# A change to a kernel

A Trainium2 kernel in Tile. Each change is traced through the code before it is run; then its result is given, and at the end why.

## The inputs

From the reference program:

~~~python
kernel_name = 'mk_conv_seq_d1_conv_nchw512_3e84c6'
def setup_inputs(seed: int = 0):
    np.random.seed(seed)
    _w = jnp.asarray
    def _rec_inputs():
        import jax
        import jax.numpy as jnp
        _gk = jax.random.key(seed)
        x = -0.0001732 + 1 * jax.random.normal(jax.random.fold_in(_gk, 1), (4, 512, 48, 48), jnp.float32)
        return x
    x = _rec_inputs()
    def _L0_conv_setup():
        import math
        import jax, jax.numpy as jnp
        import numpy as np
        EPS = 1e-05
        NUM_GROUPS = 32
        def _group_norm(x, scale, bias):
            b, c, h, w = x.shape
            xr = x.reshape(b, NUM_GROUPS, c // NUM_GROUPS, h, w)
            mean = xr.mean(axis=(2, 3, 4), keepdims=True)
            var = xr.var(axis=(2, 3, 4), keepdims=True)
            xn = ((xr - mean) * jax.lax.rsqrt(var + EPS)).reshape(b, c, h, w)
            return xn * scale[None, :, None, None] + bias[None, :, None, None]
        key = jax.random.key(seed)
        ks = jax.random.split(key, 4)
        B, C, H, W = (4, 512, 48, 48)
        return {'x': jax.random.normal(ks[0], (B, C, H, W), dtype=jnp.float32), 'gn_scale': jnp.ones((C,), dtype=jnp.float32), 'gn_bias': jnp.zeros((C,), dtype=jnp.float32), 'qkv_w': jax.random.normal(ks[1], (3 * C, C), dtype=jnp.float32) * (1.0 / math.sqrt(C)), 'qkv_b': jnp.zeros((3 * C,), dtype=jnp.float32), 'proj_w': jax.random.normal(ks[2], (C, C), dtype=jnp.float32) * (1.0 / math.sqrt(C)), 'proj_b': jnp.zeros((C,), dtype=jnp.float32), 'num_heads': 8}
    _L0_conv_all = _L0_conv_setup()
    _L0_conv_in = {k: v for k, v in _L0_conv_all.items() if k in ('gn_scale', 'gn_bias', 'qkv_w', 'qkv_b', 'proj_w', 'proj_b', )}
    del _L0_conv_all
    return {
        "x": x,
        "L0_conv_gn_scale": _L0_conv_in["gn_scale"],
        "L0_conv_gn_bias": _L0_conv_in["gn_bias"],
        "L0_conv_qkv_w": _L0_conv_in["qkv_w"],
        "L0_conv_qkv_b": _L0_conv_in["qkv_b"],
        "L0_conv_proj_w": _L0_conv_in["proj_w"],
        "L0_conv_proj_b": _L0_conv_in["proj_b"],
    }
~~~

## The kernel

This version passes the check below. Parts that the changes do not touch are left out, as marked.

~~~python
import math
from collections import deque
from contextlib import ExitStack
import numpy as np
import concourse.bass as bass
import concourse.tile as tile
from concourse import mybir
from concourse._compat import with_exitstack
from concourse.masks import make_identity
F32 = mybir.dt.float32
F32R = mybir.dt.float32r
F16 = mybir.dt.float16
I32 = mybir.dt.int32
AF = mybir.ActivationFunctionType
ALU = mybir.AluOpType
AX = mybir.AxisListType
PSUM = bass.MemoryType.PSUM
DRAM = bass.MemoryType.DRAM
B, C, T = 4, 512, 48 * 48
HEADS, D = 8, 64
GROUP = C // 32
EPS = 1e-5
P = 128
NC = C // P
NPAIR = HEADS // 2
NG = B * NPAIR
NT = T // P
SCALE = float(np.float16(1.0 / math.sqrt(math.sqrt(D))))
BURST = 3
BEHIND = 2
LAG = 2
GTB = 384
GNB = T // GTB
GTPB = GTB // P
QB = 512
QBLOCKS = [(o, min(QB, T - o)) for o in range(0, T, QB)]
NQ = len(QBLOCKS)
SUM_MIN, SUM_MAX = 256.0, 60000.0
# ... lines 39 to 50 left out
):
    nc = tc.nc
    const = ctx.enter_context(tc.tile_pool(name="const", bufs=1))
    xpool = ctx.enter_context(tc.tile_pool(name="xpool", bufs=2))
    blkp = ctx.enter_context(tc.tile_pool(name="blkp", bufs=2))
    apool = ctx.enter_context(tc.tile_pool(name="apool", bufs=5))
    ppool = ctx.enter_context(tc.tile_pool(name="ppool", bufs=4))
    work = ctx.enter_context(tc.tile_pool(name="work", bufs=2))
    ps_s = ctx.enter_context(tc.tile_pool(name="ps_s", bufs=2, space=PSUM))
    ps_av = ctx.enter_context(tc.tile_pool(name="ps_av", bufs=1, space=PSUM))
    ps_m = ctx.enter_context(tc.tile_pool(name="ps_m", bufs=2, space=PSUM))
    ps_w = ctx.enter_context(tc.tile_pool(name="ps_w", bufs=1, space=PSUM))
    def load_x(b):
        chunks = []
        for c in range(NC):
            t = xpool.tile([P, T], F32, tag=f"x{c}", name=f"x_{b}_{c}")
            for h in range(2):
                cols = bass.ts(h, T // 2)
                nc.sync.dma_start(t[:, cols], x[b, bass.ts(c, P), cols])
            chunks.append(t)
        return chunks
    xs = {0: load_x(0)}
    gsc = const.tile([P, NC], F32, name="gsc")
    gbi = const.tile([P, NC], F32, name="gbi")
    bqkv = const.tile([P, 3 * NC], F32, name="bqkv")
    bproj = const.tile([P, NC], F32, name="bproj")
    wqkv = const.tile([P, NC, 3 * C], F32, name="wqkv")
    wproj = const.tile([P, NC, C], F32, name="wproj")
# ... lines 79 to 88 left out
    ident = const.tile([P, P], F16, name="ident")
    make_identity(nc, ident)
    gmat = const.tile([P, P // GROUP, GROUP], F32, name="gmat")
# ... lines 92 to 103 left out
    mhalf = const.tile([P, NC], F32, name="mhalf")
    nc.gpsimd.memset(mhalf, -0.5)
    bqk = const.tile([P, 2 * NC], F32, name="bqk")
    nc.vector.tensor_scalar(bqk, bqkv[:, : 2 * NC], SCALE, None, ALU.mult)
    kq = []
    for s in range(2):
        ke = const.tile([P, T], F16, name=f"ke{s}")
        ko = const.tile([P, T], F16, name=f"ko{s}")
        qe = const.tile([P, T], F16, name=f"qe{s}")
        qo = const.tile([P, T], F16, name=f"qo{s}")
        vv = const.tile([P, NT, 2, D + 1], F16, name=f"vv{s}")
# ... lines 115 to 120 left out
    sums = []
    for s in range(2):
        t = const.tile([P, GTB], F32, name=f"sums{s}")
# ... lines 124 to 126 left out
    def norm_items(b):
        mv = work.tile([P, NC, 2], F32, tag="mv", name=f"mv_{b}")
        items = []
        def chunk(c):
            st = work.tile([P, GNB, 6], F32, tag="st", name=f"st_{b}_{c}")
            for j in range(GNB):
                nc.vector.bn_stats(st[:, j, :], xs[b][c][:, bass.ts(j, GTB)])
            nc.vector.bn_aggr(mv[:, c, :], st.rearrange("p j s -> p (j s)"))
        def finish():
            pm = ps_w.tile([P, NC], F32, tag="pw", name=f"gmean_{b}")
            nc.tensor.matmul(pm, gmat2, mv[:, :, 0], start=True, stop=True)
            mean = work.tile([P, NC], F32, tag="gmean", name=f"mean_{b}")
            nc.vector.tensor_copy(mean, pm)
            dev = work.tile([P, NC], F32, tag="gdev", name=f"dev_{b}")
            nc.vector.tensor_tensor(dev, mv[:, :, 0], mean, ALU.subtract)
            dev2 = work.tile([P, NC], F32, tag="gdev2", name=f"dev2_{b}")
            nc.vector.tensor_tensor(dev2, dev, dev, ALU.mult)
            var = work.tile([P, NC], F32, tag="gvar", name=f"var_{b}")
            nc.vector.tensor_tensor(var, mv[:, :, 1], dev2, ALU.add)
            pv = ps_w.tile([P, NC], F32, tag="pw", name=f"gvar_{b}")
            nc.tensor.matmul(pv, gmat2, var, start=True, stop=True)
            veps = work.tile([P, NC], F32, tag="veps", name=f"veps_{b}")
            nc.vector.tensor_scalar(veps, pv, EPS, None, ALU.add)
            rstd = work.tile([P, NC], F32, tag="rstd", name=f"rstd_{b}")
            nc.gpsimd.tensor_tensor(rstd, veps, mhalf, ALU.pow)
            ga = work.tile([P, NC], F32, tag="ga", name=f"ga_{b}")
            nc.vector.tensor_tensor(ga, rstd, gsc, ALU.mult)
            mga = work.tile([P, NC], F32, tag="mga", name=f"mga_{b}")
            nc.vector.tensor_tensor(mga, mean, ga, ALU.mult)
            gb = work.tile([P, NC], F32, tag="gb", name=f"gb_{b}")
# ... lines 157 to 162 left out
    def pair_items(g):
# ... lines 164 to 167 left out
        def load_hn(key, j):
            t = blkp.tile([P, NC, GTB], F32, tag="blk", name=f"hn_{g}_{key}")
# ... lines 170 to 180 left out
        def mm(part, key, c, name):
            if c == 0:
                pw[name] = ps_w.tile([P, GTB], F32, tag="pw", name=f"{name}_{g}")
            o = part * C + pr * P
            nc.tensor.matmul(
                pw[name],
                wqkv[:, c, o : o + P],
                hn[key][:, c, :],
                start=(c == 0),
                stop=(c == NC - 1),
            )
        def project(part, key, name, done):
            for c in range(NC):
                def one(c=c):
                    mm(part, key, c, name)
                    if c == NC - 1:
                        done(pw[name])
                items.append((0.64, one))
        def put_qk(part, j, even, odd):
            def done(ps):
                col = part * NPAIR + pr
                for lo, t in ((0, even), (D, odd)):
                    nc.scalar.activation(
                        t[lo : lo + D, bass.ts(j, GTB)],
                        ps[lo : lo + D, :],
                        AF.Identity,
                        bias=bqk[lo : lo + D, col : col + 1],
                        scale=SCALE,
                    )
            return done
        def put_v(j):
            def done(ps):
                vt = work.tile([P, GTB], F16, tag="vt", name=f"vt_{g}_{j}")
                col = 2 * NPAIR + pr
                nc.scalar.activation(vt, ps, AF.Identity, bias=bqkv[:, col : col + 1])
                pt = ps_w.tile([P, GTPB, 2, D], F16, tag="pw", name=f"vtr_{g}_{j}")
                for i in range(GTPB):
                    nc.tensor.transpose(
                        pt[:, i, :, :].rearrange("p h d -> p (h d)"),
                        vt[:, bass.ts(i, P)],
                        ident,
                    )
                nc.vector.tensor_copy(vv[:, bass.ts(j, GTPB), :, 0:D], pt)
            return done
        def max_tile(j, i, s, mx):
            t0 = (j * GTPB + i) * P
            for h, (q, k) in enumerate(((qe, ke), (qo, ko))):
                lo = h * D
                pm = ps_m.tile([P, GTB], F32, tag="pm", name=f"pm_{g}_{j}_{i}_{s}_{h}")
# ... lines 230 to 237 left out
        def put_max(j, mx):
            nm = work.tile([P, 2, GTPB], F32, tag="nm", name=f"nm_{g}_{j}")
            nc.vector.tensor_reduce(nm, mx, AX.X, ALU.max, negate=True)
            hl = work.tile([P, 2, GTPB, 2], F16, tag="hl", name=f"hl_{g}_{j}")
            nc.vector.tensor_copy(hl[:, :, :, 0], nm)
            nc.vector.tensor_tensor(hl[:, :, :, 1], nm, hl[:, :, :, 0], ALU.subtract)
            pt = ps_w.tile([P, GTB], F32, tag="pw", name=f"mt_{g}_{j}")
# ... lines 245 to 257 left out
        for j in range(GNB):
# ... lines 259 to 262 left out
            def new_mx(j=j, mx=mx):
                mx[0] = work.tile([P, 2, GTPB, GNB], F32, tag="mx", name=f"mx_{g}_{j}")
# ... lines 265 to 273 left out
    atts = {}
    def proj_items(b, j):
        cols = bass.ts(j, GTB)
        at, pw = {}, {}
        def load():
            at[0] = blkp.tile([P, NC, GTB], F32, tag="blk", name=f"a32_{b}_{j}")
            for c in range(NC):
                nc.gpsimd.tensor_copy(at[0][:, c, :], atts[b * NPAIR + c][:, cols])
        def one(o, c):
            if c == 0:
                pw[o] = ps_w.tile([P, GTB], F32, tag="pw", name=f"pr_{b}_{j}_{o}")
# ... lines 285 to 302 left out
    def attend(g, items):
        ke, ko, qe, qo, vv = kq[g % 2]
        heads = ((ke, qe, D + 2), (ko, qo, P))
        att = apool.tile([P, T], F16, tag="att", name=f"att_{g}")
        atts[g] = att
# ... lines 308 to 310 left out
        pt, av, avs = {}, {}, {}
        def scores(k):
            j, h, s = steps[k]
            kk, qq, rows = heads[h]
            ps = ps_s.tile([P, 2, 512], F32, tag="ps", name=f"ps_{g}_{k}")
# ... lines 316 to 323 left out
            pt[k] = ppool.tile([P, 2, GTB], F16, tag="p", name=f"p_{g}_{k}")
            nc.scalar.activation(pt[k], ps[:, :, :GTB], AF.Exp)
        def values(k):
            j, h, s = steps[k]
            if s == 0:
                av[0] = ps_av.tile([D + 1, GTB], F32, tag="av", name=f"av_{g}_{j}_{h}")
# ... lines 330 to 340 left out
            if h == 0:
                avs[j] = work.tile([P, GTB], F32, tag="avs", bufs=3, name=f"avs_{g}_{j}")
# ... lines 343 to 348 left out
            inv = work.tile([P, GTB], F32, tag="inv", name=f"inv_{g}_{j}")
            nc.vector.reciprocal(inv[0:97, :], sm[0:97, :])
            for jj in (j - 1, j):
                r = 64 * (jj % 2)
                ib = work.tile([P, GTB], F32, tag="ib", name=f"ib_{g}_{jj}")
# ... lines 354 to 373 left out
    def merged(items, at_block):
        found = []
        for it in items:
            if it[0] == "block":
                found += at_block(it[1])
            else:
                found.append(it)
        return found
    nothing = lambda j: []
    for _, run in norm_items(0) + merged(pair_items(0), nothing):
        run()
    last = B * NPAIR - 1
# ... lines 386 to 399 left out
        for _, run in proj_items(B - 1, j):
# ... lines 401 to 414 left out
):
    nc = tc.nc
    const = ctx.enter_context(tc.tile_pool(name="const", bufs=1))
    xpool = ctx.enter_context(tc.tile_pool(name="xpool", bufs=1))
    qkp = ctx.enter_context(tc.tile_pool(name="qkp", bufs=3))
    vpool = ctx.enter_context(tc.tile_pool(name="vpool", bufs=1))
    apool = ctx.enter_context(tc.tile_pool(name="apool", bufs=8))
    ppool = ctx.enter_context(tc.tile_pool(name="ppool", bufs=3))
    work = ctx.enter_context(tc.tile_pool(name="work", bufs=2))
    small = ctx.enter_context(tc.tile_pool(name="small", bufs=2))
    dram = ctx.enter_context(tc.tile_pool(name="dram", bufs=4, space=DRAM))
    ps_s = ctx.enter_context(tc.tile_pool(name="ps_s", bufs=3, space=PSUM))
    ps_av = ctx.enter_context(tc.tile_pool(name="ps_av", bufs=1, space=PSUM))
    ps_w = ctx.enter_context(tc.tile_pool(name="ps_w", bufs=1, space=PSUM))
    hn = {}
    def load_x(b, j, c, engine):
        o, n = QBLOCKS[j]
        t = xpool.tile([P, n], F32, tag=f"x{c}_{j}", name=f"x_{b}_{c}_{j}")
        engine.dma_start(t, x[b, bass.ts(c, P), o : o + n])
        hn[b, c, j] = t
    def load_block(b, j):
        for c in range(NC):
            load_x(b, j, c, nc.sync)
    gsc = const.tile([P, NC], F32, name="gsc")
    gbi = const.tile([P, NC], F32, name="gbi")
    bqkv = const.tile([P, 3 * NC], F32, name="bqkv")
    bproj = const.tile([P, NC], F32, name="bproj")
    wqkv = const.tile([P, NC, 3 * C], F32, name="wqkv")
    nc.gpsimd.dma_start(gsc, gn_scale)
    nc.gpsimd.dma_start(gbi, gn_bias)
    nc.gpsimd.dma_start(bqkv, qkv_b)
    nc.gpsimd.dma_start(bproj, proj_b)
    bv = const.tile([P, C], F32, name="bv")
    brow = dram.tile([1, C], F32, tag="brow", bufs=1, name="brow")
    nc.gpsimd.dma_start(
        brow.rearrange("a (n p) -> a n p", p=P),
        qkv_b[:, 2 * NC :].rearrange("p n -> n p").unsqueeze(0),
    )
    nc.gpsimd.dma_start(bv, brow.to_broadcast((P, C)))
    def load_w(part, cols, engine):
        cols = slice(part * C + cols.start, part * C + cols.stop)
        engine.dma_start(
            wqkv[:, :, cols], qkv_wT[:, cols].rearrange("(c p) o -> p c o", p=P)
        )
    load_w(1, slice(0, P), nc.scalar)
    for c in range(NC):
        for j in range(NQ):
            load_x(0, j, c, nc.scalar if c == 0 and j % 2 else nc.sync)
        if c == 0:
            load_w(0, slice(0, P), nc.scalar)
    load_w(1, slice(P, C), nc.sync)
    load_w(0, slice(P, C), nc.sync)
    load_w(2, slice(0, C), nc.sync)
    whi = const.tile([P, NC, C], F32R, name="whi")
    wlo = const.tile([P, NC, C], F32R, name="wlo")
    wproj = {}
    def load_wproj(c):
        wproj[c] = work.tile([P, C], F32, tag="res", bufs=3, name=f"wproj_{c}")
        nc.sync.dma_start(wproj[c], proj_wT[bass.ts(c, P), :])
    def split_wproj(c):
        w = wproj.pop(c)
        nc.vector.tensor_copy(whi[:, c, :], w)
        nc.vector.tensor_tensor(
            wlo[:, c, :], w, whi[:, c, :].bitcast(F32), ALU.subtract
        )
    gmat = const.tile([P, P // GROUP, GROUP], F32, name="gmat")
# ... lines 481 to 492 left out
    mhalf = const.tile([P, NC], F32, name="mhalf")
    nc.gpsimd.memset(mhalf, -0.5)
    ones = const.tile([P, 1], F32, name="ones")
    nc.gpsimd.memset(ones, 1.0)
    ones16 = const.tile([P, D], F16, name="ones16")
    nc.gpsimd.memset(ones16, 1.0)
    fine = const.tile([P, 2, QB // P], F32, name="fine")
    nc.gpsimd.memset(fine, 1.0)
    alone = [True]
    def chain_bank(name):
        if alone[0]:
            return ps_s.tile([P, 2, QB], F32, tag="ps", name=name)[:, 0, :]
        return ps_w.tile([P, QB], F32, tag="pw", name=name)
    stat, coef = {}, {}
    ALL = range(NC)
    def stats(b, j, c):
        if b not in stat:
            stat[b] = (
                small.tile([P, NC, NQ, 6], F32, tag="st", bufs=1, name=f"st_{b}"),
                small.tile([P, NC, 2], F32, tag="mv", name=f"mv_{b}"),
            )
        nc.vector.bn_stats(stat[b][0][:, c, j, :], hn[b, c, j])
    def aggregate(b, chunks=ALL):
        st, mv = stat[b]
        for c in chunks:
            nc.vector.bn_aggr(mv[:, c, :], st[:, c].rearrange("p j s -> p (j s)"))
    def columns(b, chunks, *names):
        for n in names:
            if (n, b) not in coef:
                coef[n, b] = small.tile([P, NC], F32, tag=n, name=f"{n}_{b}")
        return [coef[n, b][:, chunks[0] : chunks[-1] + 1] for n in names]
    def group_mean(b, bank, chunks=ALL):
        mv = stat[b][1][:, chunks[0] : chunks[-1] + 1]
        pm = bank[:, : len(chunks)]
        mean, dev, dev2, var = columns(b, chunks, "gmean", "gdev", "gdev2", "gvar")
        nc.tensor.matmul(pm, gmat2, mv[:, :, 0], start=True, stop=True)
        nc.vector.tensor_copy(mean, pm)
        nc.vector.tensor_tensor(dev, mv[:, :, 0], mean, ALU.subtract)
        nc.vector.tensor_tensor(dev2, dev, dev, ALU.mult)
        nc.vector.tensor_tensor(var, mv[:, :, 1], dev2, ALU.add)
    def group_rstd(b, bank, chunks=ALL):
        pv = bank[:, : len(chunks)]
        veps, rstd, var = columns(b, chunks, "veps", "rstd", "gvar")
        nc.tensor.matmul(pv, gmat2, var, start=True, stop=True)
        nc.vector.tensor_scalar(veps, pv, EPS, None, ALU.add)
        nc.gpsimd.tensor_tensor(rstd, veps, mhalf[:, : len(chunks)], ALU.pow)
    def coefficients(b, chunks=ALL):
        cs = slice(chunks[0], chunks[-1] + 1)
        ga, mga, gb, rstd, mean = columns(
            b, chunks, "ga", "mga", "gb", "rstd", "gmean"
        )
        nc.vector.tensor_tensor(ga, rstd, gsc[:, cs], ALU.mult)
        nc.vector.tensor_tensor(mga, mean, ga, ALU.mult)
        nc.vector.tensor_tensor(gb, gbi[:, cs], mga, ALU.subtract)
    def norm(b, j, c):
        t = hn[b, c, j]
        ga, gb = columns(b, (c,), "ga", "gb")
        nc.vector.tensor_scalar(t, t, ga, gb, ALU.mult, ALU.add)
    def norm_chunk(b, c):
        ga, gb = columns(b, (c,), "ga", "gb")
        for j in range(NQ):
            t = hn[b, c, j]
            nc.scalar.activation(t, t, AF.Identity, bias=gb, scale=ga)
    def piece(us, run, first=False, last=False, when=None):
        return [us, run, first, last, when, 0, NG]
    def chain_pieces(us, one, steps):
        def run(chunks):
            for c in chunks:
                one(c)
        return [
            piece(us * len(chunks), lambda chunks=chunks: run(chunks), i == 0, last)
            for i, chunks in enumerate(steps)
            for last in (i == len(steps) - 1,)
        ]
    HALVES = (range(NC // 2), range(NC // 2, NC))
    WHOLE = (range(NC),)
    qk = {}
    def qk_steps(g, part, j, bank=None):
# ... lines 571 to 573 left out
        def one(c):
            if g not in qk:
                qk[g] = [
                    qkp.tile([P, T], F16, tag=a, name=f"{a}_{g}") for a in ("q", "k")
# ... lines 578 to 600 left out
    def qk_chain(g, part, j):
        n = QBLOCKS[j][1]
        steps = qk_steps(g, part, j)
        return chain_pieces(n / 600.0, steps, HALVES if n == QB else WHOLE)
    vv = {}
    def v_chain(b, half, i):
        cols = bass.ts(half, C // 2)
        pw = {}
        def one(a):
            if a == 0:
                if i == 0:
                    vv[b, half] = vpool.tile(
                        [P, NT, C // 2], F16, tag=f"v{half}", name=f"v{half}_{b}"
                    )
                pw[0] = chain_bank(f"pv_{b}_{half}_{i}").rearrange(
                    "p (a n) -> p a n", a=2
                )
            at = (i + a) * P % QB
            for c in range(NC):
                for lo in (0, D):
                    nc.tensor.matmul(
                        pw[0][lo : lo + D, a, :],
                        hn[b, c, i * P // QB][:, at + lo : at + lo + D],
                        wqkv[:, c, 2 * C + half * C // 2 :][:, : C // 2],
                        start=(c == 0),
                        stop=(c == NC - 1),
                    )
            if a == 1:
                nc.vector.tensor_tensor(
                    vv[b, half][:, i : i + 2, :],
                    pw[0],
                    bv[:, cols].unsqueeze(1).to_broadcast((P, 2, C // 2)),
                    ALU.add,
                )
        return chain_pieces(1.72, one, (range(1), range(1, 2)))
    atts, res, at32 = {}, {}, {}
    def residual(b, j, m):
        o, n = QBLOCKS[j]
        if at_end(b, j):
            tag = f"x{m}_{j - NQ + 2}"
            xt = xpool.tile([P, QB], F32, tag=tag, name=f"r_{b}_{j}_{m}")[:, :n]
        else:
            xt = work.tile([P, QB], F32, tag="res", bufs=3, name=f"r_{b}_{j}_{m}")
            xt = xt[:, :n]
        nc.sync.dma_start(xt, x[b, bass.ts(m, P), o : o + n])
        res[b, j, m] = xt
    def at_end(b, j):
        return b == B - 1 and j >= NQ - 2
    def att32(b, j, pairs=range(NC)):
        o, n = QBLOCKS[j]
        if (b, j) not in at32:
            if at_end(b, j):
                at32[b, j] = [
                    xpool.tile([P, n], F32R, tag=f"x{c}_{j}", name=f"a32_{b}_{j}_{c}")
                    for c in range(NC)
                ]
            else:
                t = work.tile(
                    [P, NC, QB], F32R, tag="a32", bufs=1, name=f"a32_{b}_{j}"
                )
                at32[b, j] = [t[:, c, :n] for c in range(NC)]
        for c in pairs:
            engine = nc.vector if direct(b * NPAIR + c, j) else nc.gpsimd
            engine.tensor_copy(at32[b, j][c], atts[b * NPAIR + c][:, o : o + n])
    def proj_chain(b, j, m, ps):
        n = QBLOCKS[j][1]
        for c in range(NC):
            for i, w in enumerate((whi, wlo)):
                nc.tensor.matmul(
                    ps[:, :n],
                    w[:, c, bass.ts(m, P)],
                    at32[b, j][c],
                    start=(c == 0 and i == 0),
                    stop=(c == NC - 1 and i == 1),
                )
    def proj_end(b, j, m, ps):
        o, n = QBLOCKS[j]
        xt = res.pop((b, j, m))
        nc.vector.scalar_tensor_tensor(
            xt, ps[:, :n], bproj[:, m : m + 1], xt, ALU.add, ALU.add
        )
        nc.sync.dma_start(out[b, bass.ts(m, P), o : o + n], xt)
    def proj_pieces(b, j):
        n = QBLOCKS[j][1]
        def run(chunk):
            bank = chain_bank(f"pr_{b}_{j}_{chunk[0]}")
            places = [bank[:, i * n : (i + 1) * n] for i in range(len(chunk))]
            for m, ps in zip(chunk, places):
                proj_chain(b, j, m, ps)
            for m, ps in zip(chunk, places):
                proj_end(b, j, m, ps)
        def ahead(k):
            if k < NQ * NC and not at_end(b, k // NC):
                residual(b, k // NC, k % NC)
        convert = [
            piece(0.0, lambda: att32(b, j, (NC - 1,) if at_end(b, j) else range(NC)))
        ]
        chains = []
        per = QB // n
        for m in range(0, NC, per):
            chunk = range(m, m + per)
            loads = [j * NC + i + 2 for i in chunk]
            if (j, m) == (0, 0):
                loads = [0, 1] + loads
            chains.append(
                [piece(0.0, lambda i=i: ahead(i)) for i in loads]
                + [piece(QB / 290.0, lambda chunk=chunk: run(chunk), True, True)]
            )
        return convert, chains
    av, acc, pts, avx, sums, rowd = {}, {}, {}, {}, {}, {}
    stream = []
    for g in range(NG):
        for j, (o, n) in enumerate(QBLOCKS):
            count = NT * n // QB // BURST
            stream += [(g, j, k, k == count - 1) for k in range(count)]
    per_pair = len(stream) // NG
    per_batch = per_pair * NPAIR
    def scores(u):
        g, j, k, _ = u
        o, n = QBLOCKS[j]
        per = QB // n
        qt, kt = qk[g]
        pt = ppool.tile([P, BURST, 2, QB], F16, tag="p", name=f"p_{g}_{j}_{k}")
        for r in range(BURST):
            ps = ps_s.tile([P, 2, QB], F32, tag="ps", name=f"ps_{g}_{j}_{k}_{r}")
            for a in range(per):
                i = (k * BURST + r) * per + a
                for h in range(2):
                    rows = slice(h * D, (h + 1) * D)
# ... lines 730 to 737 left out
        pts[u] = pt
    def values(u):
        g, j, k, last = u
        b, pr = divmod(g, NPAIR)
        o, n = QBLOCKS[j]
        per = QB // n
        pt = pts.pop(u)
        if k == 0:
            if j == 0:
                atts[g] = apool.tile([P, T], F16, tag="att", name=f"att_{g}")
            av[0] = ps_av.tile([P, QB], F32, tag="av", name=f"av_{g}_{j}")
        for r in range(BURST):
            for a in range(per):
                i = (k * BURST + r) * per + a
                for h in range(2):
                    lo = h * D
                    nc.tensor.matmul(
                        av[0][lo : lo + D, :n],
                        vv[b, pr // 2][:, i, pr % 2 * P + lo : pr % 2 * P + lo + D],
                        pt[:, r, h, a * n : (a + 1) * n],
# ... lines 758 to 760 left out
        if last:
            avx[g, j] = work.tile([P, QB], F32, tag="avx", name=f"avx_{g}_{j}")
            nc.vector.tensor_copy(avx[g, j][:, :n], av[0][:, :n])
    def direct(g, j):
        return g == NG - 1 and j >= NQ - 2
    def add(u):
        g, j, k, last = u
        pt = pts[u]
        if k == 0:
            acc[g, j] = [pt]
            return
        if last and direct(g, j):
            acc[g, j].append(pt)
            return
        before = acc[g, j][0]
        if k == 1:
            acc[g, j] = [
                work.tile(
                    [P, BURST, 2, QB], F16, tag="acc", bufs=1, name=f"acc_{g}_{j}"
                )
            ]
        t = acc[g, j][0]
        nc.vector.tensor_tensor(t, before, pt, ALU.add)
        if last:
            for r in range(1, BURST):
                nc.vector.tensor_tensor(t[:, 0], t[:, 0], t[:, r], ALU.add)
            acc[g, j] = [t[:, :1]]
    def add_up(g, j):
        o, n = QBLOCKS[j]
        per = QB // n
        sl = ps_av.tile([P, QB], F32, tag="av", name=f"sl_{g}_{j}")
        steps = [
            (t, r, a)
            for t in acc.pop((g, j))
            for r in range(t.shape[1])
            for a in range(per)
        ]
        for i, (t, r, a) in enumerate(steps):
            for h in range(2):
                lo = h * D
                nc.tensor.matmul(
                    sl[lo : lo + D, :n],
                    ones16,
                    t[:, r, h, a * n : (a + 1) * n],
                    start=(i == 0),
                    stop=(i == len(steps) - 1),
                )
        def rows():
            sx = work.tile([P, QB], F32, tag="rows", name=f"slx_{g}_{j}")
            nc.vector.tensor_copy(sx[:, :n], sl[:, :n])
            sm = small.tile([P, 2, QB // P], F32, tag="sums", name=f"sums_{g}_{j}")
            for h in range(2):
                nc.sync.dma_start(sm[:, h, : n // P], sx[h * D : h * D + 1, :n])
            sums[g, j] = sm
            return sx
        if direct(g, j):
            source = rows() if n == QB else sl
            inv = work.tile([P, QB], F32, tag="rows", name=f"inv_{g}_{j}")
            nc.vector.reciprocal(inv[:, :n], source[:, :n])
            nc.vector.tensor_tensor(
                atts[g][:, o : o + n], avx.pop((g, j))[:, :n], inv[:, :n], ALU.mult
            )
            if source is sl:
                rows()
        else:
            rows()
    def check_sums(g, j):
        n = QBLOCKS[j][1]
        sm = sums[g, j][:, :, : n // P]
        ok = fine[:, :, : n // P]
        for op, limit in ((ALU.is_ge, SUM_MIN), (ALU.is_le, SUM_MAX)):
            t = small.tile([P, 2, QB // P], F32, tag="in", name=f"in_{g}_{j}")
            t = t[:, :, : n // P]
            nc.gpsimd.tensor_scalar(t, sm, limit, None, op)
            nc.gpsimd.tensor_tensor(ok, ok, t, ALU.mult)
    def invert(g, j):
        n = QBLOCKS[j][1]
        per = n // P
        inv = small.tile([P, 2, QB // P], F32, tag="inv", name=f"inv_{g}_{j}")
        nc.vector.reciprocal(inv[:, :, :per], sums[g, j][:, :, :per])
        row = dram.tile([2, QB], F32, tag="row", name=f"row_{g}_{j}")
        nc.sync.dma_start(
            row[:, :n].rearrange("h (p i) -> p h i", i=per), inv[:, :, :per]
        )
        rowd[g, j] = row
    def divide(g, j):
        o, n = QBLOCKS[j]
        row = rowd.pop((g, j))
        ib = work.tile([P, QB], F32, tag="rows", name=f"ib_{g}_{j}")
        for h in range(2):
            nc.sync.dma_start(
                ib[h * D : (h + 1) * D, :n], row[h : h + 1, :n].to_broadcast((D, n))
            )
        nc.gpsimd.tensor_tensor(
            atts[g][:, o : o + n], avx.pop((g, j))[:, :n], ib[:, :n], ALU.mult
        )
    beside = []
    def put(pieces, after=0, need=NG):
        for p in pieces:
            p[5], p[6] = after, need
        beside.extend(pieces)
    def put_run(run, *args, when=None):
        put([piece(0.05, lambda: run(*args), when=when)])
    now = [0]
    tasks, loads = deque(), deque()
    normed, turn = set(), {}
    def reload(b, j):
        def run():
            load_block(b, j)
            for c in range(NC):
                tasks.append((now[0] + 3, lambda c=c: stats(b, j, c)))
            if j == NQ - 1:
                tasks.append((now[0] + 3, lambda: step(aggregate, b)))
        loads.append((now[0] + 1, run))
    def step(run, b, *args):
        run(b, *args)
        turn[run, b] = now[0]
    def follows(run, b):
        return lambda: turn.get((run, b), now[0]) < now[0]
    def norm_bank(b):
        return ps_s.tile([P, 2, QB], F32, tag="ps", name=f"norm_{b}")[:, 0, :]
    def group_scale(b):
        group_rstd(b, norm_bank(b))
        tasks.append((now[0] + 1, lambda: coefficients(b)))
        for j in range(NQ):
            for c in range(NC):
                def run(j=j, c=c):
                    norm(b, j, c)
                    normed.add((b, j, c))
                tasks.append((now[0] + 1, run))
    def do_tasks(room):
        n = now[0]
        while loads and loads[0][0] <= n:
            loads.popleft()[1]()
        while tasks and tasks[0][0] <= n and room > 0:
            tasks.popleft()[1]()
            room -= 1
    def put_qk(g, part, blocks=range(NQ)):
        for j in blocks:
            put(qk_chain(g, part, j), (g - 2) * per_pair - 1, g)
    def put_v(b, half):
        for i in range(0, NT, 2):
            g = b * NPAIR + 2 * half
            pieces = v_chain(b, half, i)
            last = (b, i * P // QB, NC - 1)
            if half == 0:
                pieces[0][4] = lambda last=last: last in normed
            put(pieces, (g - 2) * per_pair + 1, g)
    ends = [i for i, u in enumerate(stream) if u[3]]
    projs = {(b, j): proj_pieces(b, j) for b in range(B) for j in range(NQ)}
    def ready(b, j):
        return BEHIND + (2 if direct((b + 1) * NPAIR - 1, j) else 5)
    def put_convert(b, j):
        end = ends[((b + 1) * NPAIR - 1) * NQ + j]
        put(projs[b, j][0], end + ready(b, j))
    def put_proj(b, j, *which):
        end = ends[((b + 1) * NPAIR - 1) * NQ + j]
        for i in which or range(len(projs[b, j][1])):
            put(projs[b, j][1][i], end + ready(b, j) + 1)
    for b in range(B):
        g = b * NPAIR
        old = b - 1
        if b == 0:
            for j in range(NQ):
                if j < NC:
                    put_run(load_wproj, j)
                if j > 0:
                    put_run(split_wproj, j - 1)
                put_qk(g + 1, 1, (j,))
                put_qk(g + 1, 0, (j,))
        put_qk(g + 2, 1)
        put_qk(g + 2, 0)
        put_v(b, 1)
        if b == B - 1:
            put_convert(old, 0)
            put_qk(g + 3, 1)
            for j in range(NQ):
                put_qk(g + 3, 0, (j,))
                put_proj(old, j)
                if j + 1 < NQ:
                    put_convert(old, j + 1)
            for j in range(NQ - 2):
                put_convert(b, j)
                put_proj(b, j)
                if j < 2:
                    for m in range(NC):
                        put_run(residual, b, NQ - 2 + j, m)
                    put_run(att32, b, NQ - 2 + j, range(NC - 1))
            put_convert(b, NQ - 2)
            put_proj(b, NQ - 2)
            continue
        for j in range(NQ):
            if j == 3 and b > 0:
                put_convert(old, 0)
            put_qk(g + 3, 1, (j,))
            put_qk(g + 3, 0, (j,))
            put_run(reload, b + 1, j)
        norms = [
            (
                lambda b=b: step(group_mean, b + 1, norm_bank(b + 1)),
                follows(aggregate, b + 1),
            ),
            (lambda b=b: group_scale(b + 1), follows(group_mean, b + 1)),
        ]
        if b > 0:
# ... lines 966 to 985 left out
    banks = [
        ps_s.tile([P, 2, QB], F32, tag="ps", name=f"ps_{i}") for i in range(3)
    ]
    chains = [qk_steps(0, *a, banks[i // 2][:, i % 2, :]) for i, a in enumerate(six)]
    def all_stats(c):
        for j in range(NQ):
            stats(0, j, c)
        aggregate(0, (c,))
    def small_bank(name):
        return ps_w.tile([P, QB], F32, tag="pw", name=name)
# ... lines 996 to 999 left out
    for c in range(NC):
# ... lines 1001 to 1003 left out
            all_stats(c + 2)
        for i, chain in enumerate(chains):
            chain(c)
            if c + 1 < NC and i == 1:
                group_mean(0, small_bank(f"mean_0_{c + 1}"), (c + 1,))
            if c + 1 < NC and i == 3:
                group_rstd(0, small_bank(f"var_0_{c + 1}"), (c + 1,))
    for j in range(1, NQ):
        for p in qk_chain(0, 0, j):
# ... lines 1013 to 1018 left out
    def issue():
        us, run = beside.pop(0)[:2]
        run()
        credit[0] -= us
    def fill(n):
        now[0] = n
        idle = beside and beside[0][4] and not beside[0][4]()
        do_tasks(5 if idle else 0 if ended(n - 1) else 1 if ended(n - BEHIND - 1) else 2)
        rate, work = 0.0, 0.0
        for us, _, _, _, _, _, need in beside:
            work += us
            left = min(need * per_pair, len(stream)) - n
            rate = max(rate, work / max(left, 1))
        credit[0] = min(credit[0] + rate, 4.0)
        closed = False
        while beside:
            us, _, first, last, when, after, _ = beside[0]
            if after > n or (first and closed) or (when and not when()):
                break
            if credit[0] < us / 2:
                break
            issue()
            closed = closed or last
    def wanted(g):
        while any(p[6] <= g for p in beside):
            while loads:
                loads.popleft()[1]()
            while tasks:
                tasks.popleft()[1]()
            issue()
            credit[0] = max(credit[0], 0.0)
    ended = lambda n: 0 <= n < len(stream) and stream[n][3]
    end = len(stream)
    for n in range(end):
        summed = stream[n - BEHIND - 1][:2] if ended(n - BEHIND - 1) else None
        if summed:
            add_up(*summed)
        wanted(stream[n][0])
        scores(stream[n])
        if n > 0:
            add(stream[n - 1])
        if summed:
            fill(n)
        if n >= BEHIND:
            values(stream[n - BEHIND])
        if ended(n - BEHIND - 2):
            check_sums(*stream[n - BEHIND - 2][:2])
            if not direct(*stream[n - BEHIND - 2][:2]):
                invert(*stream[n - BEHIND - 2][:2])
        if ended(n - BEHIND - 3):
            divide(*stream[n - BEHIND - 3][:2])
        if not summed:
            fill(n)
    alone[0] = True
    add(stream[-1])
    for u in stream[-BEHIND:]:
        values(u)
    check_sums(NG - 1, NQ - 2)
    add_up(NG - 1, NQ - 1)
    att32(B - 1, NQ - 1, (NC - 1,))
    while beside:
        issue()
    check_sums(NG - 1, NQ - 1)
    for pieces in projs[B - 1, NQ - 1][1]:
        for p in pieces:
            p[1]()
    good = small.tile([P, 1], F32, tag="good", bufs=1, name="good")
    nc.vector.tensor_reduce(good, fine.rearrange("p h i -> p (h i)"), AX.X, ALU.add)
    pf = chain_bank("count")[:1, :1]
    nc.tensor.matmul(pf, good, ones, start=True, stop=True)
    nc.vector.tensor_scalar(flag, pf, float(2 * QB) - 0.5, None, ALU.is_lt)
@with_exitstack
def group_norm_attention(ctx: ExitStack, tc: tile.TileContext, *args):
    nc = tc.nc
    keep = ctx.enter_context(tc.tile_pool(name="keep", bufs=1))
    flag = keep.tile([1, 1], I32, name="flag")
    with tc.manual_schedule(engines={mybir.EngineType.PE, mybir.EngineType.DVE}):
        fast_path(tc, flag, *args)
    fails = nc.values_load(
        flag[0:1, 0:1],
        min_val=0,
        max_val=1,
        skip_runtime_bounds_check_because="it is the result of a comparison",
    )
    with tc.If(fails > 0):
        general_path(tc, *args)
def kernel(
# ... lines 1106 to 1112 left out
):
    import concourse.bacc as bacc
    from concourse.bass_utils import run_bass_kernel_spmd
    def columns(v):
        return np.ascontiguousarray(np.asarray(v).reshape(-1, P).T)
# ... lines 1118 to 1127 left out
    args = [
        nc.dram_tensor(n, a.shape, mybir.dt.from_np(a.dtype), kind="ExternalInput").ap()
        for n, a in arrays.items()
    ]
    out = nc.dram_tensor("out_dram", (B, C, T), F32, kind="ExternalOutput").ap()
# ... lines 1133 to 1137 left out
~~~

## The check

Each version is built for the chip and then run in the instruction-level simulator with its race detector on. The run must end, and the outputs must be finite and agree with the reference within bounds. A version can fail by a data race, a semaphore race, a deadlock, NaN or inf, wrong values, a read of memory that it has not written, or a refusal by the build. The simulator fills memory that was never written with NaN and refuses most reads of bytes that still belong to an earlier tile. Tile gives a tile its slot at its first write; tiles of one tag take their slots in the order in which the code first writes them, while other ready work may be reordered; a deadlock over slots is found when the kernel is built.

## Change 1, to the kernel above

~~~diff
--- before.py
+++ after.py
@@ -444,13 +444,6 @@
     nc.gpsimd.dma_start(gbi, gn_bias)
     nc.gpsimd.dma_start(bqkv, qkv_b)
     nc.gpsimd.dma_start(bproj, proj_b)
-    bv = const.tile([P, C], F32, name="bv")
-    brow = dram.tile([1, C], F32, tag="brow", bufs=1, name="brow")
-    nc.gpsimd.dma_start(
-        brow.rearrange("a (n p) -> a n p", p=P),
-        qkv_b[:, 2 * NC :].rearrange("p n -> n p").unsqueeze(0),
-    )
-    nc.gpsimd.dma_start(bv, brow.to_broadcast((P, C)))
     def load_w(part, cols, engine):
         cols = slice(part * C + cols.start, part * C + cols.stop)
         engine.dma_start(
@@ -465,6 +458,13 @@
     load_w(1, slice(P, C), nc.sync)
     load_w(0, slice(P, C), nc.sync)
     load_w(2, slice(0, C), nc.sync)
+    bv = const.tile([P, C], F32, name="bv")
+    brow = dram.tile([1, C], F32, tag="brow", bufs=1, name="brow")
+    nc.sync.dma_start(
+        brow.rearrange("a (n p) -> a n p", p=P),
+        qkv_b[:, 2 * NC :].rearrange("p n -> n p").unsqueeze(0),
+    )
+    nc.sync.dma_start(bv, brow.to_broadcast((P, C)))
     whi = const.tile([P, NC, C], F32R, name="whi")
     wlo = const.tile([P, NC, C], F32R, name="wlo")
     wproj = {}
@@ -633,17 +633,31 @@
                     ALU.add,
                 )
         return chain_pieces(1.72, one, (range(1), range(1, 2)))
+    now = [0]
+    tasks, loads = deque(), deque()
+    normed, turn = {}, {}
     atts, res, at32 = {}, {}, {}
-    def residual(b, j, m):
+    proj_list = [
+        (j, range(m, m + QB // n))
+        for j, (_, n) in enumerate(QBLOCKS)
+        for m in range(0, NC, QB // n)
+    ]
+    def rows_of(dram_tensor, b, j, chunks):
         o, n = QBLOCKS[j]
+        found = dram_tensor[b, chunks[0] * P : (chunks[-1] + 1) * P, o : o + n]
+        return found.rearrange("(m p) n -> p m n", p=P)
+    def residual(b, j, chunks):
+        n = QBLOCKS[j][1]
         if at_end(b, j):
-            tag = f"x{m}_{j - NQ + 2}"
-            xt = xpool.tile([P, QB], F32, tag=tag, name=f"r_{b}_{j}_{m}")[:, :n]
+            tag = f"x{chunks[0]}_{j - NQ + 2}"
+            xt = xpool.tile([P, QB], F32, tag=tag, name=f"r_{b}_{j}_{chunks[0]}")
         else:
-            xt = work.tile([P, QB], F32, tag="res", bufs=3, name=f"r_{b}_{j}_{m}")
-            xt = xt[:, :n]
-        nc.sync.dma_start(xt, x[b, bass.ts(m, P), o : o + n])
-        res[b, j, m] = xt
+            xt = work.tile(
+                [P, QB], F32, tag="res", bufs=3, name=f"r_{b}_{j}_{chunks[0]}"
+            )
+        xt = xt.rearrange("p (m n) -> p m n", n=n)
+        nc.sync.dma_start(xt, rows_of(x, b, j, chunks))
+        res[b, j, chunks[0]] = xt
     def at_end(b, j):
         return b == B - 1 and j >= NQ - 2
     def att32(b, j, pairs=range(NC)):
@@ -673,41 +687,41 @@
                     start=(c == 0 and i == 0),
                     stop=(c == NC - 1 and i == 1),
                 )
-    def proj_end(b, j, m, ps):
-        o, n = QBLOCKS[j]
-        xt = res.pop((b, j, m))
-        nc.vector.scalar_tensor_tensor(
-            xt, ps[:, :n], bproj[:, m : m + 1], xt, ALU.add, ALU.add
-        )
-        nc.sync.dma_start(out[b, bass.ts(m, P), o : o + n], xt)
     def proj_pieces(b, j):
         n = QBLOCKS[j][1]
-        def run(chunk):
-            bank = chain_bank(f"pr_{b}_{j}_{chunk[0]}")
-            places = [bank[:, i * n : (i + 1) * n] for i in range(len(chunk))]
-            for m, ps in zip(chunk, places):
+        def run(chunks):
+            bank = chain_bank(f"pr_{b}_{j}_{chunks[0]}")
+            places = [bank[:, i * n : (i + 1) * n] for i in range(len(chunks))]
+            for m, ps in zip(chunks, places):
                 proj_chain(b, j, m, ps)
-            for m, ps in zip(chunk, places):
-                proj_end(b, j, m, ps)
+            xt = res.pop((b, j, chunks[0]))
+            for i, m in enumerate(chunks):
+                nc.vector.scalar_tensor_tensor(
+                    xt[:, i], places[i], bproj[:, m : m + 1], xt[:, i], ALU.add, ALU.add
+                )
+            loads.append(
+                (
+                    now[0] + 1,
+                    lambda: nc.sync.dma_start(rows_of(out, b, j, chunks), xt),
+                )
+            )
         def ahead(k):
-            if k < NQ * NC and not at_end(b, k // NC):
-                residual(b, k // NC, k % NC)
+            if k < len(proj_list) and not at_end(b, proj_list[k][0]):
+                residual(b, *proj_list[k])
         convert = [
             piece(0.0, lambda: att32(b, j, (NC - 1,) if at_end(b, j) else range(NC)))
         ]
         chains = []
-        per = QB // n
-        for m in range(0, NC, per):
-            chunk = range(m, m + per)
-            loads = [j * NC + i + 2 for i in chunk]
-            if (j, m) == (0, 0):
-                loads = [0, 1] + loads
+        for k, (jj, chunks) in enumerate(proj_list):
+            if jj != j:
+                continue
             chains.append(
-                [piece(0.0, lambda i=i: ahead(i)) for i in loads]
-                + [piece(QB / 290.0, lambda chunk=chunk: run(chunk), True, True)]
+                [piece(0.0, lambda k=k: ahead(k)) for k in ([0] if k == 0 else [])]
+                + [piece(0.0, lambda k=k: ahead(k + 1))]
+                + [piece(QB / 290.0, lambda chunks=chunks: run(chunks), True, True)]
             )
         return convert, chains
-    av, acc, pts, avx, sums, rowd = {}, {}, {}, {}, {}, {}
+    av, acc, pts, avx, sums, rowd, ibs = {}, {}, {}, {}, {}, {}, {}
     stream = []
     for g in range(NG):
         for j, (o, n) in enumerate(QBLOCKS):
@@ -769,7 +783,7 @@
         if k == 0:
             acc[g, j] = [pt]
             return
-        if last and direct(g, j):
+        if direct(g, j) and (last or j == NQ - 1):
             acc[g, j].append(pt)
             return
         before = acc[g, j][0]
@@ -817,7 +831,8 @@
             source = rows() if n == QB else sl
             inv = work.tile([P, QB], F32, tag="rows", name=f"inv_{g}_{j}")
             nc.vector.reciprocal(inv[:, :n], source[:, :n])
-            nc.vector.tensor_tensor(
+            engine = nc.vector if source is sl else nc.gpsimd
+            engine.tensor_tensor(
                 atts[g][:, o : o + n], avx.pop((g, j))[:, :n], inv[:, :n], ALU.mult
             )
             if source is sl:
@@ -843,16 +858,22 @@
             row[:, :n].rearrange("h (p i) -> p h i", i=per), inv[:, :, :per]
         )
         rowd[g, j] = row
-    def divide(g, j):
-        o, n = QBLOCKS[j]
+    def spread(g, j):
+        n = QBLOCKS[j][1]
         row = rowd.pop((g, j))
         ib = work.tile([P, QB], F32, tag="rows", name=f"ib_{g}_{j}")
         for h in range(2):
             nc.sync.dma_start(
                 ib[h * D : (h + 1) * D, :n], row[h : h + 1, :n].to_broadcast((D, n))
             )
+        ibs[g, j] = ib
+    def divide(g, j):
+        o, n = QBLOCKS[j]
         nc.gpsimd.tensor_tensor(
-            atts[g][:, o : o + n], avx.pop((g, j))[:, :n], ib[:, :n], ALU.mult
+            atts[g][:, o : o + n],
+            avx.pop((g, j))[:, :n],
+            ibs.pop((g, j))[:, :n],
+            ALU.mult,
         )
     beside = []
     def put(pieces, after=0, need=NG):
@@ -861,9 +882,6 @@
         beside.extend(pieces)
     def put_run(run, *args, when=None):
         put([piece(0.05, lambda: run(*args), when=when)])
-    now = [0]
-    tasks, loads = deque(), deque()
-    normed, turn = set(), {}
     def reload(b, j):
         def run():
             load_block(b, j)
@@ -886,7 +904,7 @@
             for c in range(NC):
                 def run(j=j, c=c):
                     norm(b, j, c)
-                    normed.add((b, j, c))
+                    normed[b, j, c] = now[0]
                 tasks.append((now[0] + 1, run))
     def do_tasks(room):
         n = now[0]
@@ -904,12 +922,12 @@
             pieces = v_chain(b, half, i)
             last = (b, i * P // QB, NC - 1)
             if half == 0:
-                pieces[0][4] = lambda last=last: last in normed
+                pieces[0][4] = lambda last=last: normed.get(last, now[0]) < now[0]
             put(pieces, (g - 2) * per_pair + 1, g)
     ends = [i for i, u in enumerate(stream) if u[3]]
     projs = {(b, j): proj_pieces(b, j) for b in range(B) for j in range(NQ)}
     def ready(b, j):
-        return BEHIND + (2 if direct((b + 1) * NPAIR - 1, j) else 5)
+        return BEHIND + (2 if direct((b + 1) * NPAIR - 1, j) else 6)
     def put_convert(b, j):
         end = ends[((b + 1) * NPAIR - 1) * NQ + j]
         put(projs[b, j][0], end + ready(b, j))
@@ -932,10 +950,10 @@
         put_qk(g + 2, 0)
         put_v(b, 1)
         if b == B - 1:
+            put_qk(g + 3, 1)
+            put_qk(g + 3, 0)
             put_convert(old, 0)
-            put_qk(g + 3, 1)
             for j in range(NQ):
-                put_qk(g + 3, 0, (j,))
                 put_proj(old, j)
                 if j + 1 < NQ:
                     put_convert(old, j + 1)
@@ -943,8 +961,9 @@
                 put_convert(b, j)
                 put_proj(b, j)
                 if j < 2:
-                    for m in range(NC):
-                        put_run(residual, b, NQ - 2 + j, m)
+                    for jj, chunks in proj_list:
+                        if jj == NQ - 2 + j:
+                            put_run(residual, b, jj, chunks)
                     put_run(att32, b, NQ - 2 + j, range(NC - 1))
             put_convert(b, NQ - 2)
             put_proj(b, NQ - 2)
@@ -1004,9 +1023,9 @@
             all_stats(c + 2)
         for i, chain in enumerate(chains):
             chain(c)
-            if c + 1 < NC and i == 1:
+            if c + 1 < NC and i == 0:
                 group_mean(0, small_bank(f"mean_0_{c + 1}"), (c + 1,))
-            if c + 1 < NC and i == 3:
+            if c + 1 < NC and i == 2:
                 group_rstd(0, small_bank(f"var_0_{c + 1}"), (c + 1,))
     for j in range(1, NQ):
         for p in qk_chain(0, 0, j):
@@ -1023,7 +1042,11 @@
     def fill(n):
         now[0] = n
         idle = beside and beside[0][4] and not beside[0][4]()
-        do_tasks(5 if idle else 0 if ended(n - 1) else 1 if ended(n - BEHIND - 1) else 2)
+        do_tasks(
+            (2 if idle else 0)
+            if ended(n - 1)
+            else (2 if idle else 1) if ended(n - BEHIND - 1) else 4 if idle else 2
+        )
         rate, work = 0.0, 0.0
         for us, _, _, _, _, _, need in beside:
             work += us
@@ -1065,8 +1088,10 @@
             check_sums(*stream[n - BEHIND - 2][:2])
             if not direct(*stream[n - BEHIND - 2][:2]):
                 invert(*stream[n - BEHIND - 2][:2])
-        if ended(n - BEHIND - 3):
-            divide(*stream[n - BEHIND - 3][:2])
+        if ended(n - BEHIND - 3) and not direct(*stream[n - BEHIND - 3][:2]):
+            spread(*stream[n - BEHIND - 3][:2])
+        if ended(n - BEHIND - 4) and not direct(*stream[n - BEHIND - 4][:2]):
+            divide(*stream[n - BEHIND - 4][:2])
         if not summed:
             fill(n)
     alone[0] = True
@@ -1076,12 +1101,13 @@
     check_sums(NG - 1, NQ - 2)
     add_up(NG - 1, NQ - 1)
     att32(B - 1, NQ - 1, (NC - 1,))
+    for pieces in projs[B - 1, NQ - 1][1]:
+        beside.extend(pieces)
     while beside:
         issue()
+        while loads:
+            loads.popleft()[1]()
     check_sums(NG - 1, NQ - 1)
-    for pieces in projs[B - 1, NQ - 1][1]:
-        for p in pieces:
-            p[1]()
     good = small.tile([P, 1], F32, tag="good", bufs=1, name="good")
     nc.vector.tensor_reduce(good, fine.rearrange("p h i -> p (h i)"), AX.X, ALU.add)
     pf = chain_bank("count")[:1, :1]
@@ -1092,7 +1118,9 @@
     nc = tc.nc
     keep = ctx.enter_context(tc.tile_pool(name="keep", bufs=1))
     flag = keep.tile([1, 1], I32, name="flag")
-    with tc.manual_schedule(engines={mybir.EngineType.PE, mybir.EngineType.DVE}):
+    kinds = mybir.EngineType
+    engines = {kinds.PE, kinds.DVE, kinds.Pool, kinds.SP, kinds.Activation}
+    with tc.manual_schedule(engines=engines):
         fast_path(tc, flag, *args)
     fails = nc.values_load(
         flag[0:1, 0:1],
~~~

### Trace

1. The hunks, in order.
- `bv`/`brow`: two DMAs move from the gpsimd queue to sync, behind `load_w(2, ...)`.
- `now`, `tasks`, `loads`, `normed`, `turn` move up; `normed` becomes a dict.
- `proj_list`, `rows_of`: `residual` loads one [P, m, n] tile per chunk group; tags `res` (3 bufs) and `x{chunks[0]}_{0,1}`.
- `proj_pieces`: inlines the end and defers the out DMA through `loads`.
- `add`: for pair 15, block 4, the `p` tiles are appended, not summed.
- `add_up`: the pair 15, block 3 product goes to gpsimd.
- `divide` splits into `spread` and `divide`, one step apart; tags `rows`, `avx`.
- `ready` 5 to 6; last-batch put order; group mean/rstd chain indices; `do_tasks` room; tail loop.
- `manual_schedule` covers five engines instead of PE and DVE.

2. `bv`. `brow.rearrange("a (n p) -> a n p", p=P)` is [1,4,128] and the source `qkv_b[:, 8:]` view is [1,4,128], strided in its last dim. There is no cast, accumulate or transpose, so an SP DMA can carry it. The DMA page of the Trainium skill gives one descriptor per element for a strided last dim and splits by a common divisor of the slowest dims: 4 engines, 128 descriptors each, far under 65,535. The same page says two DMAs on one queue are not ordered; the read is through tile `brow`, so Tile inserts the wait. First reader of `bv` is `v_chain`'s `tensor_tensor`, written later. Closed.

3. Five engines in written order. Does any written instruction need a slot whose previous tile is used only later in the text? If none does, every dependency points backwards and in-order queues cannot cycle. Each tag with a changed lifetime needs that test.

4. Tag `res`, 3 slots, with the out DMA now deferred. `proj_list` has 4×4+2 = 18 entries. Pieces run ahead(0), ahead(1), run(0), ahead(2), run(1), ahead(3), run(2). Residual 3 reuses the slot of residual 0, whose last reader is the DMA appended by run(0) with time n0+1. Can ahead(3) be issued before that DMA? It follows run(1). run(0) sets `closed = closed or last`, and run(1) has `first`, so it breaks until a later `fill`. That fill starts with `do_tasks`, whose `while loads and loads[0][0] <= n` issues the store. All `loads` entries carry now+1, so no later head entry blocks it. Through `wanted`, `loads` is emptied before every `issue()`.

5. `res`, middle and end. run(16) and run(17) are each separated in the same way; ahead(18) is skipped by `k < len(proj_list)`. The next batch's ahead(0) reuses entry 15's slot, stored before run(17); its ahead(1) reuses entry 16's, stored at the latest by the do_tasks or drain before run(17). In the tail, `issue()` is followed by a drain, and a leftover store at entry belongs to the latest run r, while ahead(r+2) needs only slot r-1. Earlier users `wproj_0..3` are split in time: `load_wproj(3)` follows `split_wproj(0)`. No forward wait here.

6. Shapes and keys. Block 4: n=256, chunks (0,1) and (2,3); [P,512] becomes [P,2,256], and `rows_of` gives [128,2,256]. Block 0: [P,1,512] on both sides. `xt[:, i]` and `places[i]` are [P,n], with one PSUM input per instruction. `res.pop((b, j, chunks[0]))` matches the store key. The lambda captures `xt` and `chunks` per call of `run`, so later calls do not overwrite them. The removed local list `loads` had the outer deque's name; now the name reaches the deque defined above.

7. The at-end tiles. Block 3 uses x0_0..x3_0; block 4 uses x0_1 and x2_1, all [P,512]. Their former tiles are `hn[3,c,0]` and `hn[3,c,1]`. The qk(15) chains stand earlier in `beside`, and block-4 `a32` uses x{c}_4. The v half-0 puts are in lines left out; half 1 is put before. `ahead` skips these blocks, and the residual pieces come before the chains that pop them.

8. Last-batch order. qk(15) has `after` = 13·per_pair-1, which delays the batch-2 projection. Does a late projection starve `att`? `apool` has 8 slots and pairs 8..15 fit them; att_15 replaces att_7 of batch 1, whose projection is queued in the b=2 list (partly left out). Nothing after att_15 asks for a slot.

9. `rows`, 2 slots. For a block ending at e: `sx` at e+3, `ib` at e+5, `divide` at e+6. Block counts are 6,6,6,6,3, so the short block's `sx` is at e+6, before that step's `divide`. It takes the older tile `sx_3`, whose DMAs were issued at e+3; `ib_3` sits in the other slot. `ib_4` at e+8 follows `divide` at e+6. On pair 15, `inv_15_3` takes `ib_15_2`'s place, divided at e2+6 while the write is at e2+9. The suspicion of a slot cycle fails on these numbers.

10. `avx`, 2 slots: written at e+2; the short block's at e+5; the next at e+11, reusing the tile divided at e+6. Block 4's at e+5 reuses block 2's, divided at e. `inv` is written at e+4 and `row` is a DRAM tile. `att32` waits until e+8, past `divide`.

11. `add` on (15,4): three `p` tiles held until the final `add_up`, with `ppool` bufs=3. The third takes the slot of (15,3,5), held in `acc[15,3]`. With e that tile's index, the third score burst is at n=e+3, exactly when `ended(n - BEHIND - 1)` runs `add_up(15,3)`, before `scores`. No burst follows. Final steps: 3 tiles × 3 × 2 = 18, all 18 key tiles, fp32 accumulation in PSUM.

12. gpsimd product for (15,3): `atts`, `avx`, `inv` are all SBUF; `source` is `rows()` there and the vector reciprocal reads it. The PSUM-sourced block keeps vector. `check_sums(15,3)` falls at e+4 = end, hence the explicit call after the loop.

13. `normed.get(last, now[0]) < now[0]` is false when absent and true one step later; `wanted` drains tasks without asking `when`, so no Python loop stalls. Changed `do_tasks` room only delays the entries of `tasks`. FIFO order, together with the `when` conditions in `fill` and the drain in `wanted`, keeps stats, aggregate, mean, rstd, norm.

14. Early chain: mean after chain 0 and rstd after chain 2 still precede the next trip's normalisation; lines 996–1003 are partly left out. PE issues rstd's matmul after mean's DVE steps, all backward dependencies, with `pw` read before its next tile.

15. Tail: (3,4) pieces extend `beside` after `att32(B - 1, NQ - 1, (NC - 1,))`; the batch-3 block-3 convert and chains come first. The last run's store is drained inside the loop, so every output block is written. `check_sums(NG - 1, NQ - 1)` still precedes `tensor_reduce` of `fine`.

16. Weighing. No printed line gives a forward dependency, on something written later, under five in-order engines. The riskiest new access is residual k+3 overwriting a `res` slot whose store is deferred; `if after > n or (first and closed)` together with the drain at the head of `do_tasks` closes it. Remaining doubt lies in the left-out lines and in how the builder takes all engines in written order. The forecast is a pass.

Verdict before the run: it passes the check (chance of passing: 80 in 100).

### Result

The version passed the check.

## Why change 1 passed

A near version deadlocked:

~~~text
DeadlockException: Deadlock detected!
Tile r_0_4_1_6901 (needed by I-6902, InstDMACopy from kernel.py::648) is waiting for a slot of tag 'res' of pool 'work' (bufs=3); all of that tag's slots are held by r_0_3_2_6817, r_0_3_3_6858, r_0_4_0_6899.
If the tiles on a line above must be live at the same time, raise bufs= for their tag or give some of them another tag.
  line 1154, in kernel: with tile.TileContext(nc) as tc:
~~~

From that version to this one (the hunks that bear on the fault; one other is left out):

~~~diff
--- before.py
+++ after.py
@@ -638,14 +638,25 @@
     normed, turn = {}, {}
     atts, res, at32 = {}, {}, {}
-    def residual(b, j, m):
+    proj_list = [
+        (j, range(m, m + QB // n))
+        for j, (_, n) in enumerate(QBLOCKS)
+        for m in range(0, NC, QB // n)
+    ]
+    def rows_of(dram_tensor, b, j, chunks):
         o, n = QBLOCKS[j]
+        found = dram_tensor[b, chunks[0] * P : (chunks[-1] + 1) * P, o : o + n]
+        return found.rearrange("(m p) n -> p m n", p=P)
+    def residual(b, j, chunks):
+        n = QBLOCKS[j][1]
         if at_end(b, j):
-            tag = f"x{m}_{j - NQ + 2}"
-            xt = xpool.tile([P, QB], F32, tag=tag, name=f"r_{b}_{j}_{m}")[:, :n]
+            tag = f"x{chunks[0]}_{j - NQ + 2}"
+            xt = xpool.tile([P, QB], F32, tag=tag, name=f"r_{b}_{j}_{chunks[0]}")
         else:
-            xt = work.tile([P, QB], F32, tag="res", bufs=3, name=f"r_{b}_{j}_{m}")
-            xt = xt[:, :n]
-        nc.sync.dma_start(xt, x[b, bass.ts(m, P), o : o + n])
-        res[b, j, m] = xt
+            xt = work.tile(
+                [P, QB], F32, tag="res", bufs=3, name=f"r_{b}_{j}_{chunks[0]}"
+            )
+        xt = xt.rearrange("p (m n) -> p m n", n=n)
+        nc.sync.dma_start(xt, rows_of(x, b, j, chunks))
+        res[b, j, chunks[0]] = xt
     def at_end(b, j):
         return b == B - 1 and j >= NQ - 2
@@ -677,41 +688,36 @@
                     stop=(c == NC - 1 and i == 1),
                 )
-    def proj_end(b, j, m, ps):
-        o, n = QBLOCKS[j]
-        xt = res.pop((b, j, m))
-        nc.vector.scalar_tensor_tensor(
-            xt, ps[:, :n], bproj[:, m : m + 1], xt, ALU.add, ALU.add
-        )
-        def store():
-            nc.sync.dma_start(out[b, bass.ts(m, P), o : o + n], xt)
-        loads.append((now[0] + 1, store))
     def proj_pieces(b, j):
         n = QBLOCKS[j][1]
-        def run(chunk):
-            bank = chain_bank(f"pr_{b}_{j}_{chunk[0]}")
-            places = [bank[:, i * n : (i + 1) * n] for i in range(len(chunk))]
-            for m, ps in zip(chunk, places):
+        def run(chunks):
+            bank = chain_bank(f"pr_{b}_{j}_{chunks[0]}")
+            places = [bank[:, i * n : (i + 1) * n] for i in range(len(chunks))]
+            for m, ps in zip(chunks, places):
                 proj_chain(b, j, m, ps)
-            for m, ps in zip(chunk, places):
-                proj_end(b, j, m, ps)
+            xt = res.pop((b, j, chunks[0]))
+            for i, m in enumerate(chunks):
+                nc.vector.scalar_tensor_tensor(
+                    xt[:, i], places[i], bproj[:, m : m + 1], xt[:, i], ALU.add, ALU.add
+                )
+            loads.append(
+                (
+                    now[0] + 1,
+                    lambda: nc.sync.dma_start(rows_of(out, b, j, chunks), xt),
+                )
+            )
         def ahead(k):
-            if k < NQ * NC and not at_end(b, k // NC):
-                residual(b, k // NC, k % NC)
+            if k < len(proj_list) and not at_end(b, proj_list[k][0]):
+                residual(b, *proj_list[k])
         convert = [
             piece(0.0, lambda: att32(b, j, (NC - 1,) if at_end(b, j) else range(NC)))
         ]
         chains = []
-        per = QB // n
-        for m in range(0, NC, per):
-            chunk = range(m, m + per)
-            first = j * NC + m + per
-            coming = list(range(first, first + (per if j + 1 < NQ else 2)))
-            if j == NQ - 2 and m == NC - 1:
-                coming = [first, first + 1]
-            if (j, m) == (0, 0):
-                coming = [0] + coming
+        for k, (jj, chunks) in enumerate(proj_list):
+            if jj != j:
+                continue
             chains.append(
-                [piece(0.0, lambda i=i: ahead(i)) for i in coming]
-                + [piece(QB / 290.0, lambda chunk=chunk: run(chunk), True, True)]
+                [piece(0.0, lambda k=k: ahead(k)) for k in ([0] if k == 0 else [])]
+                + [piece(0.0, lambda k=k: ahead(k + 1))]
+                + [piece(QB / 290.0, lambda chunks=chunks: run(chunks), True, True)]
             )
         return convert, chains
~~~

The tightest place is tag `res` with `bufs=3`, because stores are now deferred through `loads.append(...)` to a later `fill` or drain. `ahead(k + 1)` is written before `run(chunks)` of entry k. At that point at most three tiles are live: entry k-1 (store possibly pending), k and k+1. Entry k-2's store has been written, because `first and closed` puts successive runs in different fills and each `fill` begins with `do_tasks`; `wanted` and the tail drain `loads` around each `issue()`.

The near version kept one tile per m and, at `j == NQ - 2 and m == NC - 1`, set `coming = [first, first + 1]`, which is [16, 17]. These two pieces follow the run of (3, 2). They are not `first`, so `closed` does not stop them, and at zero cost they go in the same fill while credit is not negative. `r_0_4_1` then needed a fourth slot, while `r_0_3_2` (store not yet written), `r_0_3_3` and `r_0_4_0` held three. The message names these four. The blocked load stood ahead of the freeing store in the SP order that `manual_schedule` fixes, so they likely closed the cycle.

The passing version makes each pair of block 4 one tile, the first of them `r_0_4_0`, loaded by one `ahead`. The slot rule comes from the message; the live count comes from the code.

On a chip. No chip run of this version is shown, and a pass in the simulator leaves that open.

The trace in hindsight. The forecast was right. Step 4 decided it: it asked whether a `res` load can be written before the store that frees its slot, and closed that with `first and closed` and the drain in `do_tasks`. Recounted and agreeing: 18 entries, blocks of 6,6,6,6,3, `spread` at e+5 and `divide` at e+6, 18 key tiles. Step 7 (half-0 `v` puts), step 8 (batch 1's projection) and step 14 rested partly on left-out lines. The pass settles step 16's doubt about five engines in written order, and the slot questions of steps 8 to 11, for the build and the simulator only.

To carry over. When a store is deferred to a later step while loads of the same tag run ahead under a fixed issue order, count the live tiles at each load, the pending store included, and check that the store freeing the slot is written before that load, especially where the number of loads per step changes.
